# A change to a kernel

A Trainium2 kernel in raw Bass. Each change is traced through the code before it is run; then its result is given, and at the end why.

## The inputs

The reference program's inputs, by name, type and shape:

~~~text
x: float32 [128, 64, 512]
adj: bool [128, 64, 64]
L0_gnn_ln1_g: float32 [512]
L0_gnn_ln1_b: float32 [512]
L0_gnn_ln2_g: float32 [512]
L0_gnn_ln2_b: float32 [512]
L0_gnn_Wq: float32 [512, 512]
L0_gnn_bq: float32 [512]
L0_gnn_Wk: float32 [512, 512]
L0_gnn_bk: float32 [512]
L0_gnn_Wv: float32 [512, 512]
L0_gnn_bv: float32 [512]
L0_gnn_Wo: float32 [512, 512]
L0_gnn_bo: float32 [512]
L0_gnn_W1: float32 [512, 2048]
L0_gnn_b1: float32 [2048]
L0_gnn_W2: float32 [2048, 512]
L0_gnn_b2: float32 [512]
~~~

## The kernel

This version passes the check below. Parts that the changes do not touch are left out, as marked.

~~~python
from contextlib import ExitStack
import concourse.bass as bass
from concourse import mybir
F32 = mybir.dt.float32
F32R = mybir.dt.float32r
U8 = mybir.dt.uint8
ALU = mybir.AluOpType
ACT = mybir.ActivationFunctionType
AX = mybir.AxisListType
P = 128
GRAPHS, NODES, HID = 128, 64, 512
HEADS = 8
HD = HID // HEADS
FF = 4 * HID
TOKENS = GRAPHS * NODES
KC = HID // P
FC = FF // P
TILES = 4
GT = TILES * P
NG = TOKENS // GT
EPS = 1e-5
SCALE = HD ** -0.5
NEG = -1.0e9 / SCALE
UNITS = 3 * KC
ORDER = [("S", 0), ("U", 0), ("U", 1), ("S", 1), ("U", 2), ("P", 0), ("U", 3), ("S", 2), ("O", 0), ("U", 4),
         ("P", 1), ("U", 5), ("S", 3), ("W", 0), ("U", 6), ("O", 1), ("P", 2), ("U", 7), ("W", 1), ("O", 2),
         ("U", 8), ("P", 3), ("U", 9), ("W", 2), ("U", 10), ("O", 3), ("U", 11),
         ("T", 0), ("T", 1), ("T", 2), ("T", 3), ("W", 3)]
LIN = 4
def kinds_of(g):
    if not isinstance(g, int):
        return "SUPOWT"
    return "SPOW" * (g >= 0) + "U" * (0 <= g + 1 < NG) + "T" * (g + 2 < NG)
def order_of(g):
    return [(k, n) for k, n in ORDER if k in kinds_of(g)]
def lin_uses(g):
    return [(g, k, n) for k, n in order_of(g) if k in "UTOW"]
def ring_place(g, kind, n):
    if isinstance(g, int):
        uses = [u for i in range(-2, g + 1) for u in lin_uses(i)]
        at = uses.index((g, kind, n))
        return at % LIN, uses[at - LIN] if at >= LIN else None
    uses = lin_uses(g)
    at = [u[1:] for u in uses].index((kind, n))
    assert len(uses) % LIN == 0 and len(lin_uses(-2) + lin_uses(-1) + lin_uses(0)) % LIN == 0
    return at % LIN, uses[at - LIN] if at >= LIN else (g - 1, *uses[at - LIN][1:])
def bank_of(g, kind, n):
    return ring_place(g, kind, n)[0]
def wait(eng, sem, value):
    if not isinstance(value, int) or value > 0:
        eng.wait_ge(sem, value)
def is_first(g):
    return isinstance(g, int) and g == 0
def is_last(g):
    return isinstance(g, int) and g == NG - 1
# ... lines 56 to 63 left out
WCH = 8
PIECES = [(1, 0)] + [p for c in range(1, WCH) for p in ((1, c), (2, c - 1))] + [(2, WCH - 1)]
RAW = 3
HR = 4
LAG = 2
def adj_layer(nc, x_dram, adj, ln1_g, ln1_b, ln2_g, ln2_b, wq, bq, wk, bk, wv, bv, wo, bo, w1, b1, w2, b2, out_dram):
    x1_dram = nc.dram_tensor("x1_scratch", (TOKENS, HID), F32, kind="Internal").ap()
# ... lines 71 to 75 left out
    with ctx:
        def placer(stack):
            return lambda name, shape, dt=F32: stack.enter_context(nc.sbuf_tensor(name, shape, dt))
        def sem(name):
            return ctx.enter_context(nc.semaphore(name))
        sb = placer(ctx)
        ident = sb("ident", [P, P])
        minus_half = sb("minus_half", [P, TILES])
        cols = sb("cols", [P, 4, KC])
        mlp_cols = sb("mlp_cols", [P, 2, KC])
        b1_cols = sb("b1_cols", [P, FC])
# ... lines 87 to 137 left out
        with ExitStack() as phase:
            lin = [phase.enter_context(nc.psum_tensor(f"lin{i}", [P, GT], F32)) for i in range(LIN)]
            ps_scores = phase.enter_context(nc.psum_tensor("ps_scores", [P, 2, HEADS, NODES], F32))
            ps_probT = phase.enter_context(nc.psum_tensor("ps_probT", [P, 2, KC, P], F32))
        with ExitStack() as phase:
            ps_out = [phase.enter_context(nc.psum_tensor(f"ps_out{i}", [P, HID], F32)) for i in range(TILES)]
            ps_t = [phase.enter_context(nc.psum_tensor(f"ps_t{i}", [P, GT], F32)) for i in range(2)]
            ps_h = [phase.enter_context(nc.psum_tensor(f"ps_h{i}", [P, GT], F32)) for i in range(2)]
        raw_w = [qT[1][:, :, :], v[1][:, :, :], softmax.rearrange("p s b h n -> p (s b) (h n)"), qT[1][:, :, :]]
# ... lines 147 to 149 left out
        xres_loaded = [sem(f"xres_loaded{i}") for i in range(2)]
        x1_stored = [sem(f"x1_stored{i}") for i in range(2)]
        w_loaded, w_hi_done, w_lo_done = ([sem(f"w{c}_{s}") for c in "qkvo"] for s in ("loaded", "hi_done", "lo_done"))
        cols_loaded, rows_loaded = sem("cols_loaded"), sem("rows_loaded")
        filled, ident_done, k_zeroed, probT_zeroed = sem("filled"), sem("ident_done"), sem("k_zeroed"), sem("probT_zeroed")
        stats_done, moments_done, var_done = sem("stats_done"), sem("moments_done"), sem("var_done")
        rstd_done, zn_done, t_done = sem("rstd_done"), sem("zn_done"), sem("t_done")
        nx_done, nx_hi_done, nx_split = sem("nx_done"), sem("nx_hi_done"), sem("nx_split")
        u_done, q_done, k_done, v_done = sem("u_done"), sem("q_done"), sem("k_done"), sem("v_done")
        s_done, neg_filled, masked, max_done = sem("s_done"), sem("neg_filled"), sem("masked"), sem("max_done")
        shifted, exp_done, sum_done, inv_done = sem("shifted"), sem("exp_done"), sem("sum_done"), sem("inv_done")
        prob_done, pt_done, probT_done = sem("prob_done"), sem("pt_done"), sem("probT_done")
        o_done, att_hi_done, att_split = sem("o_done"), sem("att_hi_done"), sem("att_split")
        mask_passed, fill_passed, stats_passed = sem("mask_passed"), sem("fill_passed"), sem("stats_passed")
        proj_done, xres_biased, x1_done = sem("proj_done"), sem("xres_biased"), sem("x1_done")
# ... lines 165 to 185 left out
        def _(sp):
            def load_x(g, par):
                wait(sp, t_done, KC * (g - 1))
                sp.dma_start(x[par][:, :, :], x_groups[g]).then_inc(x_loaded[par], 16)
            def load_mask(g, par):
                with nc.allow_non_contiguous_dma(reason="rows of 64 flags"):
                    sp.dma_start(mask[:, par], adj_groups[g]).then_inc(mask_loaded[par], 16)
            def load_xres(g, t):
                wait(sp, x1_stored[t % 2], 16 * (2 * g + t // 2))
                sp.dma_start(xres[:, t % 2], x_tiles[g * TILES + t]).then_inc(xres_loaded[t % 2], 16)
            def store_x1(g, t):
                sp.wait_ge(x1_done, TILES * g + t + 1)
                sp.dma_start(x1_tiles[g * TILES + t], xres[:, t % 2]).then_inc(x1_stored[t % 2], 16)
            def body(g, par):
                if not isinstance(g, int) or g + 3 < NG:
                    load_x(g + 3, 1 - par)
                if "U" in kinds_of(g):
                    load_mask(g + 1, 1 - par)
                load_xres(g, 0)
                load_xres(g, 1)
                if is_last(g):
                    sp.wait_ge(u_done, UNITS * NG)
                    sp.wait_ge(proj_done, TILES * g)
                    load_x1(0, 0)
                    for n in range(RAW):
                        load_piece(n)
                store_x1(g, 0)
                load_xres(g, 2)
                store_x1(g, 1)
                load_xres(g, 3)
                store_x1(g, 2)
                store_x1(g, 3)
            def load_piece(n):
                wait(sp, piece_lo, n - RAW + 1)
                to, source, _, _ = piece_views(n)
                sp.dma_start(to, source).then_inc(raw_loaded[n % RAW], 16)
            def load_x1(g, par):
                wait(sp, out_stored[par], 32 * (g - par) if not isinstance(g, int) else 64 * (g // 2))
                sp.dma_start(x1[par][:, :, :], x1_groups[g]).then_inc(x1_loaded[par], 16)
            def mlp_body(g, par):
                if not isinstance(g, int) or g + 1 < NG:
                    load_x1(g + 1, 1 - par)
                if is_first(g):
                    for n in range(RAW, len(PIECES)):
                        load_piece(n)
                for t in range(TILES):
                    sp.wait_ge(out_done, TILES * g + t + 1)
                    sp.dma_start(out_tiles[g * TILES + t], x1[par][:, t, :]).then_inc(out_stored[par], 16)
            for t in range(TILES):
                sp.dma_start(x[0][:, t, :], x_tiles[t]).then_inc(x0_loaded[t], 16)
            for i, w in enumerate((wq, wk, wv)):
                sp.dma_start(raw_w[i], w.rearrange("(c p) n -> p c n", p=P)).then_inc(w_loaded[i], 16)
            load_x(1, 1)
            load_mask(0, 0)
            sp.wait_ge(w_lo_done[0], 1)
            sp.dma_start(raw_w[3], wo.rearrange("(c p) n -> p c n", p=P)).then_inc(w_loaded[3], 16)
            load_x(2, 0)
            body(0, 0)
# ... lines 244 to 248 left out
            for i in range(2):
                sp.wait_ge(x1_stored[i], 16 * 2 * NG)
            sp.dma_start(b2_all[:, :], b2.partition_broadcast(P)).then_inc(b2_loaded, 16)
            mlp_body(0, 0)
            with sp.Fori(1, NG - 2, 2) as g:
# ... lines 254 to 259 left out
        def _(pool):
# ... lines 261 to 265 left out
            def rstd_of(g):
                pool.wait_ge(var_done, g + 1)
                pool.tensor_tensor(rstd[:, :], var_eps[:, :], minus_half[:, :], ALU.pow).then_inc(rstd_done, 1)
# ... lines 269 to 274 left out
            def body(g):
                fill_neg(g, 0)
                fill_neg(g, 1)
                bias_xres(g, 0)
                bias_xres(g, 1)
                fill_neg(g, 2)
                if "T" in kinds_of(g):
                    rstd_of(g + 2)
                fill_neg(g, 3)
                if is_last(g):
                    mlp_rstd(0)
                    split_lo(0)
                    split_lo(1)
                bias_xres(g, 2)
                bias_xres(g, 3)
            def mlp_rstd(g):
                pool.wait_ge(mlp_var_done, g + 1)
                pool.tensor_tensor(rstd[:, :], var_eps[:, :], minus_half[:, :], ALU.pow).then_inc(mlp_rstd_done, 1)
            def bias_x1(g, par, t):
                pool.wait_ge(mlp_zn_done, TILES * g + t + 1)
                pool.tensor_tensor(x1[par][:, t, :], x1[par][:, t, :], b2_all[:, :], ALU.add).then_inc(x1_biased, 1)
            def split_lo(n):
                pool.wait_ge(piece_hi, n + 1)
                source, _, hi, lo = piece_views(n)
                pool.tensor_tensor(lo, source, hi.bitcast(F32), ALU.subtract).then_inc(piece_lo, 1)
            def mlp_ln(g, par):
                mlp_rstd(g)
                for t in range(TILES):
                    bias_x1(g, par, t)
            for par in range(2):
                pool.memset(kT[par][:, :, :, :, :, :], 0.0).then_inc(k_zeroed, 1)
            rstd_of(0)
            pool.wait_ge(w_hi_done[1], 1)
            pool.tensor_tensor(w_lo[1][:, :, :], raw_w[1], w_hi[1][:, :, :].bitcast(F32), ALU.subtract)\
                .then_inc(w_lo_done[1], 1)
            for par in range(2):
                pool.memset(probT[:, par], 0.0).then_inc(probT_zeroed, 1)
            rstd_of(1)
            pool.wait_ge(rows_loaded, 16 * 2)
            pool.wait_ge(w_lo_done[2], 1)
            body(0)
            with pool.Fori(1, NG - 4, 2) as g:
                body(g)
                body(g + 1)
            for g in range(NG - 3, NG):
                body(g)
            pool.wait_ge(b2_loaded, 16)
            for m in range(FC):
                if m + LAG < len(PIECES):
# ... lines 324 to 333 left out
        @block.scalar
        def _(act):
            with nc.allow_non_contiguous_dma(reason="one value per channel"):
                for to, b in ((cols[:, 0], ln1_g), (cols[:, 1], ln1_b), (cols[:, 2], bq), (cols[:, 3], bk),
                              (mlp_cols[:, 0], ln2_g), (mlp_cols[:, 1], ln2_b), (b1_cols[:, :], b1)):
                    act.dma_start(to, b.rearrange("(c p) -> p c", p=P)).then_inc(cols_loaded, 16)
            def weight_hi(i):
                act.wait_ge(w_loaded[i], 16)
                act.activation(w_hi[i][:, :, :], raw_w[i], ACT.Copy).then_inc(w_hi_done[i], 1)
            def affine(g, k, bank):
                act.wait_ge(t_done, KC * g + k + 1)
                wait(act, nx_split, KC * g + k - 1)
                act.activation(nxT[:, k % 2], lin[bank][:, :], ACT.Identity, scale=cols[:, 0, k:k + 1],
                               bias=cols[:, 1, k:k + 1]).then_inc(nx_done, 1)
            def take_q(g, par, m, bank):
                act.wait_ge(u_done, UNITS * g + 3 * m + 1)
                act.activation(qT[par][:, m, :], lin[bank][:, :], ACT.Identity,
                               bias=cols[:, 2, m:m + 1]).then_inc(q_done, 1)
            def take_k(g, par, m, bank):
                act.wait_ge(u_done, UNITS * g + 3 * m + 2)
                for h in range(2):
                    rows = slice(h * HD, (h + 1) * HD)
                    act.activation(kT[par][rows, :, m, :, h, :],
                                   lin[bank][rows, :].rearrange("p (t a n) -> p t a n", a=2, n=NODES), ACT.Identity,
                                   bias=cols[rows, 3, m:m + 1]).then_inc(k_done, 1)
            def exponent(g, t):
                act.wait_ge(shifted, TILES * g + t + 1)
                wait(act, prob_done, TILES * g + t - 1)
                act.activation(expd[:, t % 2], scores[:, t % 2], ACT.Exp, scale=SCALE).then_inc(exp_done, 1)
            def take_probT(g, t):
                act.wait_ge(pt_done, TILES * g + t + 1)
                wait(act, o_done, TILES * g + t - 1)
                for h in range(2):
                    for a in range(2):
                        act.activation(probT[a * NODES:(a + 1) * NODES, t % 2, :, h, a, :],
                                       ps_probT[h * NODES:(h + 1) * NODES, t % 2, :, a * NODES:(a + 1) * NODES],
                                       ACT.Copy).then_inc(probT_done, 1)
            def att_hi(g, t):
                act.wait_ge(o_done, TILES * g + t + 1)
                wait(act, proj_done, TILES * g + t - 1)
                act.activation(attT_hi[:, t % 2], lin[bank_of(g, "O", t)][:, :], ACT.Copy)\
                   .then_inc(att_hi_done, 1)
            def body(g, par):
                def unit(j):
                    if "U" in kinds_of(g):
                        take = take_q if j % 3 == 0 else take_k
                        take(g + 1, 1 - par, j // 3, bank_of(g, "U", j))
                unit(0)
                exponent(g, 0)
                unit(1)
                exponent(g, 1)
                take_probT(g, 0)
                unit(3)
                if is_last(g):
                    split_hi(0)
                exponent(g, 2)
                att_hi(g, 0)
                unit(4)
                take_probT(g, 1)
                exponent(g, 3)
                if is_last(g):
                    split_hi(1)
                unit(6)
                att_hi(g, 1)
                take_probT(g, 2)
                unit(7)
                att_hi(g, 2)
                take_probT(g, 3)
                unit(9)
                unit(10)
                if is_last(g):
                    for k in range(KC):
                        mlp_affine(0, k)
                att_hi(g, 3)
                if "T" in kinds_of(g):
                    for k in range(KC):
                        affine(g + 2, k, bank_of(g, "T", k))
            def split_hi(n):
                act.wait_ge(raw_loaded[n % RAW], 16 * (n // RAW + 1))
                source, _, hi, _ = piece_views(n)
                act.activation(hi, source, ACT.Copy).then_inc(piece_hi, 1)
            def mlp_affine(g, k):
                act.wait_ge(mlp_t_done, KC * g + k + 1)
                wait(act, mlp_nx_split, KC * g + k - 1)
                act.activation(mlp_nxT[:, k % 2], ps_t[k % 2][:, :], ACT.Identity, scale=mlp_cols[:, 0, k:k + 1],
                               bias=mlp_cols[:, 1, k:k + 1]).then_inc(mlp_nx_done, 1)
            def mlp_body(g):
                for m in range(FC):
# ... lines 422 to 424 left out
                    act.activation(hT[:, m % 2], ps_h[m % 2][:, :], ACT.Gelu,
                                   bias=b1_cols[:, m:m + 1]).then_inc(gelu_done, 1)
                    if is_first(g) and m == 0:
                        act.wait_ge(proj_done, TILES * NG)
                        act.wait_ge(x1_done, TILES * NG)
                    act.wait_ge(gelu_done, n + 1)
                    wait(act, down_done, n - HR + 1)
# ... lines 432 to 438 left out
                    for k in range(KC):
                        mlp_affine(g + 1, k)
            weight_hi(0)
            act.wait_ge(cols_loaded, 16 * 7)
            affine(0, 0, bank_of(-2, "T", 0))
            affine(0, 1, bank_of(-2, "T", 1))
            weight_hi(1)
            affine(0, 2, bank_of(-2, "T", 2))
            affine(0, 3, bank_of(-2, "T", 3))
            weight_hi(2)
            act.dma_start(bv_all[:, :], bv.partition_broadcast(P)).then_inc(rows_loaded, 16)
            act.dma_start(bo_all[:, :], bo.partition_broadcast(P)).then_inc(rows_loaded, 16)
            act.wait_ge(k_zeroed, 2)
            for m in range(KC):
                take_q(0, 0, m, bank_of(-1, "U", 3 * m))
                take_k(0, 0, m, bank_of(-1, "U", 3 * m + 1))
            weight_hi(3)
            for k in range(KC):
                affine(1, k, bank_of(-1, "T", k))
            for i in range(4):
                act.wait_ge(w_lo_done[i], 1)
            body(0, 0)
            with act.Fori(1, NG - 4, 2) as g:
                body(g, 1)
                body(g + 1, 0)
            for g in range(NG - 3, NG):
                body(g, g % 2)
            mlp_body(0)
            with act.Fori(1, NG - 2, 2) as g:
                mlp_body(g)
                mlp_body(g + 1)
            mlp_body(NG - 1)
        @block.vector
        def _(dve):
            def weight_lo(i):
                dve.wait_ge(w_hi_done[i], 1)
                dve.tensor_tensor(w_lo[i][:, :, :], raw_w[i], w_hi[i][:, :, :].bitcast(F32),
                                  ALU.subtract).then_inc(w_lo_done[i], 1)
            def ln_stats(g, par, t):
                if is_first(g):
                    dve.wait_ge(x0_loaded[t], 16)
                elif t == 0:
                    dve.wait_ge(x_loaded[par], 8 * (g + par))
                dve.bn_stats(stats[:, t, :], x[par][:, t, :]).then_inc(stats_done, 1)
# ... lines 483 to 488 left out
            def ln_norm(g, par, t):
                dve.wait_ge(rstd_done, g + 1)
                dve.tensor_scalar(x[par][:, t, :], x[par][:, t, :], moments[:, t, 0:1], rstd[:, t:t + 1],
                                  ALU.subtract, ALU.mult).then_inc(zn_done, 1)
            def split_nx(g, k):
                dve.wait_ge(nx_done, KC * g + k + 1)
                wait(dve, u_done, UNITS * g)
                dve.tensor_copy(nxT_hi[:, k], nxT[:, k % 2]).then_inc(nx_hi_done, 1)
                dve.wait_ge(nx_hi_done, KC * g + k + 1)
                dve.tensor_tensor(nxT_lo[:, k], nxT[:, k % 2], nxT_hi[:, k].bitcast(F32),
                                  ALU.subtract).then_inc(nx_split, 1)
            def take_v(g, par, t, bank):
                dve.wait_ge(u_done, UNITS * g + 3 * t + 3)
                dve.tensor_tensor(v[par][:, t, :], lin[bank][:, :], bv_all[:, :], ALU.add).then_inc(v_done, 1)
            def mask_and_shift(g, par, t):
                n = TILES * g + t
                if t == 0:
                    dve.wait_ge(mask_loaded[par], 8 * (g - par) + 16)
                dve.wait_ge(neg_filled, n + 1)
                wait_apart(dve, s_done, n + 1, mask_passed)
                flags = mask[:, par, t, :].unsqueeze(1).broadcast_to((P, HEADS, NODES))
                dve.copy_predicated(scores[:, t % 2], flags, ps_scores[:, t % 2]).then_inc(masked, 1)
                dve.wait_ge(masked, n + 1)
                dve.tensor_reduce(row_max[:, :], scores[:, t % 2], AX.X, ALU.max).then_inc(max_done, 1)
                dve.wait_ge(max_done, n + 1)
                dve.tensor_tensor(scores[:, t % 2], scores[:, t % 2],
                                  row_max[:, :].unsqueeze(2).broadcast_to((P, HEADS, NODES)),
                                  ALU.subtract).then_inc(shifted, 1)
            def normalise(g, t):
                n = TILES * g + t
                dve.wait_ge(exp_done, n + 1)
                dve.tensor_reduce(row_sum[:, :], expd[:, t % 2], AX.X, ALU.add).then_inc(sum_done, 1)
                dve.wait_ge(sum_done, n + 1)
                dve.reciprocal(row_inv[:, :], row_sum[:, :]).then_inc(inv_done, 1)
                dve.wait_ge(inv_done, n + 1)
                wait(dve, pt_done, n - 1)
                dve.tensor_tensor(prob[:, t % 2], expd[:, t % 2],
                                  row_inv[:, :].unsqueeze(2).broadcast_to((P, HEADS, NODES)),
                                  ALU.mult).then_inc(prob_done, 1)
            def att_lo(g, t):
                bank = bank_of(g, "O", t)
                n = TILES * g + t
                dve.wait_ge(att_hi_done, n + 1)
                dve.tensor_tensor(attT_lo[:, t % 2], lin[bank][:, :], attT_hi[:, t % 2].bitcast(F32),
                                  ALU.subtract).then_inc(att_split, 1)
            def residual(g, t):
                bank = bank_of(g, "W", t)
                n = TILES * g + t
                dve.wait_ge(proj_done, n + 1)
                dve.wait_ge(xres_biased, n + 1)
                dve.tensor_tensor(xres[:, t % 2], lin[bank][:, :], xres[:, t % 2], ALU.add).then_inc(x1_done, 1)
            def body(g, par):
                def unit_v(t):
                    if "U" in kinds_of(g):
                        take_v(g + 1, 1 - par, t, bank_of(g, "U", 3 * t + 2))
                ln = "T" in kinds_of(g)
                mask_and_shift(g, par, 0)
# ... lines 546 to 552 left out
                    ln_stats(g + 2, par, 2)
                    ln_stats(g + 2, par, 3)
                    ln_var(g + 2)
                if is_last(g):
                    for n in range(TILES):
                        mlp_ln_stats(0, 0, n)
                    mlp_ln_var(0)
                normalise(g, 1)
                mask_and_shift(g, par, 2)
                att_lo(g, 0)
# ... lines 563 to 570 left out
                    ln_norm(g + 2, par, 2)
                    ln_norm(g + 2, par, 3)
                att_lo(g, 1)
                if is_last(g):
                    for n in range(TILES):
                        mlp_ln_norm(0, 0, n)
                normalise(g, 3)
                residual(g, 1)
                att_lo(g, 2)
                unit_v(2)
                residual(g, 2)
                if is_last(g):
                    for k in range(KC):
                        mlp_split_nx(0, k)
                att_lo(g, 3)
                unit_v(3)
                if ln:
                    for k in range(KC):
                        split_nx(g + 2, k)
                residual(g, 3)
            def mlp_ln_stats(g, par, t):
                if t == 0:
                    dve.wait_ge(x1_loaded[par], 8 * (g - par) + 16)
                dve.bn_stats(stats[:, t, :], x1[par][:, t, :]).then_inc(mlp_stats_done, 1)
            def mlp_ln_var(g):
                wait_apart(dve, mlp_stats_done, TILES * (g + 1), mlp_stats_passed)
                for t in range(TILES):
                    dve.bn_aggr(moments[:, t, :], stats[:, t, :]).then_inc(mlp_moments_done, 1)
                dve.wait_ge(mlp_moments_done, TILES * (g + 1))
                dve.tensor_scalar(var_eps[:, :], moments[:, :, 1], EPS, None, ALU.add).then_inc(mlp_var_done, 1)
            def mlp_ln_norm(g, par, t):
                dve.wait_ge(mlp_rstd_done, g + 1)
                wait(dve, mlp_t_done, KC * g)
                dve.tensor_scalar(zn[:, t, :], x1[par][:, t, :], moments[:, t, 0:1], rstd[:, t:t + 1],
                                  ALU.subtract, ALU.mult).then_inc(mlp_zn_done, 1)
            def mlp_split_nx(g, k):
                dve.wait_ge(mlp_nx_done, KC * g + k + 1)
                wait(dve, up_done, FC * g)
                dve.tensor_copy(mlp_nxT_hi[:, k], mlp_nxT[:, k % 2]).then_inc(mlp_nx_hi_done, 1)
                dve.wait_ge(mlp_nx_hi_done, KC * g + k + 1)
                dve.tensor_tensor(mlp_nxT_lo[:, k], mlp_nxT[:, k % 2], mlp_nxT_hi[:, k].bitcast(F32),
                                  ALU.subtract).then_inc(mlp_nx_split, 1)
            def mlp_body(g, par):
                more = not isinstance(g, int) or g + 1 < NG
                for m in range(FC):
                    dve.wait_ge(h_hi_done, FC * g + m + 1)
                    dve.tensor_tensor(hT_lo[:, m % HR], hT[:, m % 2], hT_hi[:, m % HR].bitcast(F32),
                                      ALU.subtract).then_inc(h_split, 1)
                    if more and 3 <= m < 3 + TILES:
                        mlp_ln_stats(g + 1, 1 - par, m - 3)
                    if more and m == 3 + TILES:
                        mlp_ln_var(g + 1)
                    if more and 9 <= m < 9 + TILES:
                        mlp_ln_norm(g + 1, 1 - par, m - 9)
                if more:
                    for k in range(KC):
                        mlp_split_nx(g + 1, k)
                dve.wait_ge(down_done, FC * (g + 1))
                for t in range(TILES):
                    dve.wait_ge(x1_biased, TILES * g + t + 1)
                    dve.tensor_tensor(x1[par][:, t, :], ps_out[t][:, :], x1[par][:, t, :], ALU.add)\
                       .then_inc(out_done, 1)
            for g in range(2):
# ... lines 634 to 636 left out
                for t in range(TILES):
                    ln_norm(g, g, t)
                if g == 0:
                    weight_lo(0)
                    for k in range(KC):
                        split_nx(0, k)
                    weight_lo(2)
            dve.wait_ge(rows_loaded, 16 * 2)
            for t in range(TILES):
                take_v(0, 0, t, bank_of(-1, "U", 3 * t + 2))
            weight_lo(3)
            for k in range(KC):
                split_nx(1, k)
            dve.wait_ge(w_lo_done[1], 1)
            dve.wait_ge(probT_zeroed, 2)
            body(0, 0)
            with dve.Fori(1, NG - 4, 2) as g:
                body(g, 1)
                body(g + 1, 0)
            for g in range(NG - 3, NG):
                body(g, g % 2)
            mlp_body(0, 0)
            with dve.Fori(1, NG - 2, 2) as g:
                mlp_body(g, 1)
                mlp_body(g + 1, 0)
            mlp_body(NG - 1, 1)
        @block.tensor
        def _(pe):
            def take_bank(g, kind, n):
                bank, last = ring_place(g, kind, n)
                if last is not None:
                    i, kind, n = last
                    which = {"U": (q_done, k_done, v_done)[n % 3], "T": nx_done, "O": att_split, "W": x1_done}[kind]
                    if kind == "U":
                        per = 2 if n % 3 == 1 else 1
                        pe.wait_ge(which, per * (KC * (i + 1) + n // 3 + 1))
                    elif kind == "T":
                        pe.wait_ge(which, KC * (i + 2) + n + 1)
                    else:
                        pe.wait_ge(which, TILES * i + n + 1)
                return lin[bank]
            def transposes(g, par, k, bank):
                pe.wait_ge(zn_done, TILES * (g + 1))
                for t in range(TILES):
                    mm = pe.transpose(bank[:, t * P:(t + 1) * P], x[par][:, t, k * P:(k + 1) * P], ident[:, :])
                mm.then_inc(t_done, 1)
            def unit(g, j, bank):
                m, which = j // 3, j % 3
                if is_first(g) and m == 0:
                    pe.wait_ge(w_lo_done[which], 1)
                for c in range(KC):
                    if j == 0:
                        pe.wait_ge(nx_split, KC * g + c + 1)
                    nx = (nxT_hi[:, c, :], nxT_lo[:, c, :])
                    if which < 2:
                        lhs = tuple(w[which][:, c, m * P:(m + 1) * P] for w in (w_hi, w_lo))
                        rhs = nx
                    else:
                        lhs = tuple(n[:, m * P:(m + 1) * P] for n in nx)
                        rhs = tuple(w[2][:, c, :] for w in (w_hi, w_lo))
                    mm = split3(pe, bank[:, :], lhs, rhs, c == 0, c == KC - 1)
                mm.then_inc(u_done, 1)
            def score(g, par, t):
                n = TILES * g + t
# ... lines 701 to 704 left out
                for m in range(KC):
                    for a in range(2):
                        mm = pe.matmul(ps_scores[a * NODES:(a + 1) * NODES, t % 2, 2 * m:2 * m + 2, :],
                                       qT[par][:, m, t * P + a * NODES:t * P + (a + 1) * NODES],
                                       kT[par][:, t, m, a, :, :], start=True, stop=True)
                mm.then_inc(s_done, 1)
            def prob_transposes(g, t):
                n = TILES * g + t
                pe.wait_ge(prob_done, n + 1)
                wait(pe, probT_done, 4 * (n - 1))
                for m in range(KC):
                    mm = pe.transpose(ps_probT[:, t % 2, m, :], prob[:, t % 2, 2 * m:2 * m + 2, :], ident[:, :])
                mm.then_inc(pt_done, 1)
            def attend(g, par, t, bank):
                pe.wait_ge(probT_done, 4 * (TILES * g + t + 1))
                if t == 0:
                    pe.wait_ge(v_done, TILES * (g + 1))
                for h in range(HEADS):
                    rows = slice((h % 2) * HD, (h % 2 + 1) * HD)
                    mm = pe.matmul(bank[rows, (h // 2) * P:(h // 2 + 1) * P], v[par][:, t, h * HD:(h + 1) * HD],
                                   probT[:, t % 2, h // 2, h % 2, :, :], start=True, stop=True)
                mm.then_inc(o_done, 1)
            def project(g, t, bank):
                if is_first(g) and t == 0:
                    pe.wait_ge(w_lo_done[3], 1)
                pe.wait_ge(att_split, TILES * g + t + 1)
                for c in range(KC):
                    mm = split3(pe, bank[:, :], tuple(a[:, t % 2, c * P:(c + 1) * P] for a in (attT_hi, attT_lo)),
                                tuple(w[3][:, c, :] for w in (w_hi, w_lo)), c == 0, c == KC - 1)
                mm.then_inc(proj_done, 1)
            def body(g, par):
                for kind, n in order_of(g):
                    if kind == "S":
                        score(g, par, n)
                    elif kind == "P":
                        prob_transposes(g, n)
                        if is_last(g) and n == TILES - 1:
                            pe.wait_ge(masked, TILES * NG)
                            mlp_transposes(0)
                    elif kind == "U":
                        unit(g + 1, n, take_bank(g, "U", n))
                    elif kind == "O":
                        attend(g, par, n, take_bank(g, "O", n))
                    elif kind == "W":
                        project(g, n, take_bank(g, "W", n))
                    else:
                        transposes(g + 2, par, n, take_bank(g, "T", n))
            def mlp_transposes(g, chunks=range(KC)):
                pe.wait_ge(mlp_zn_done, TILES * (g + 1))
                for k in chunks:
                    wait(pe, mlp_nx_done, KC * g + k - 1)
                    for t in range(TILES):
                        mm = pe.transpose(ps_t[k % 2][:, t * P:(t + 1) * P], zn[:, t, k * P:(k + 1) * P],
                                          ident[:, :])
                    mm.then_inc(mlp_t_done, 1)
            def up(g, m):
                n = FC * g + m
                wait(pe, gelu_done, n - 1)
                if is_first(g) and m % 2 == 0:
                    pe.wait_ge(piece_lo, PIECES.index((1, m // 2)) + 1)
                for c in range(KC):
                    if m == 0:
                        pe.wait_ge(mlp_nx_split, KC * g + c + 1)
                    mm = split3(pe, ps_h[m % 2][:, :], tuple(w[:, c, m * P:(m + 1) * P] for w in (w1_hi, w1_lo)),
                                (mlp_nxT_hi[:, c, :], mlp_nxT_lo[:, c, :]), c == 0, c == KC - 1)
                mm.then_inc(up_done, 1)
            def down(g, m):
                pe.wait_ge(h_split, FC * g + m + 1)
                if m == 0:
                    wait(pe, out_done, TILES * g)
                if m == 0 and is_first(g):
                    pe.wait_ge(x1_done, TILES * NG)
                if is_first(g) and m % 2 == 0:
                    pe.wait_ge(piece_lo, PIECES.index((2, m // 2)) + 1)
                for t in range(TILES):
                    mm = split3(pe, ps_out[t][:, :], tuple(h[:, m % HR, t * P:(t + 1) * P] for h in (hT_hi, hT_lo)),
                                (w2_hi[:, m, :], w2_lo[:, m, :]), m == 0, m == FC - 1)
                mm.then_inc(down_done, 1)
            def mlp_body(g):
                for m in range(FC):
                    up(g, m)
                    if m >= LAG and m < FC - 1:
                        down(g, m - LAG)
                more = not isinstance(g, int) or g + 1 < NG
                if more:
                    mlp_transposes(g + 1, (0, 1))
                down(g, FC - 3)
                if more:
                    mlp_transposes(g + 1, (2, 3))
                down(g, FC - 2)
                down(g, FC - 1)
            pe.wait_ge(ident_done, 1)
            body(-2, 0)
            body(-1, 1)
            body(0, 0)
            with pe.Fori(1, NG - 4, 2) as g:
                body(g, 1)
                body(g + 1, 0)
            for g in range(NG - 3, NG):
                body(g, g % 2)
            pe.wait_ge(probT_done, 4 * TILES * NG)
            mlp_body(0)
            with pe.Fori(1, NG - 2, 2) as g:
# ... lines 808 to 810 left out
_INS = ["x", "adj"] + [f"L0_gnn_{n}" for n in ("ln1_g", "ln1_b", "ln2_g", "ln2_b", "Wq", "bq", "Wk", "bk", "Wv", "bv",
                                               "Wo", "bo", "W1", "b1", "W2", "b2")]
def kernel(**inputs):
# ... lines 814 to 818 left out
    for name in _INS:
# ... lines 820 to 823 left out
        args.append(nc.dram_tensor(f"in_{name}", a.shape, mybir.dt.from_np(a.dtype), kind="ExternalInput").ap())
    out = nc.dram_tensor("out", (TOKENS, HID), F32, kind="ExternalOutput").ap()
# ... lines 826 to 829 left out
~~~

## The check

Each version is built for the chip and then run in the instruction-level simulator with its race detector on. The run must end, and the outputs must be finite and agree with the reference within bounds. A version can fail by a data race, a semaphore race, a deadlock, NaN or inf, wrong values, a read of memory that it has not written, or a refusal by the build. The simulator fills memory that was never written with NaN and refuses most reads of bytes that still belong to an earlier tile. The race detector takes semaphore waits and drains, with what follows from them, as order. Queue order serves between TensorE's matmuls and transposes, except in the row-tile case below; on another engine it does not order a compute instruction's write after an earlier compute instruction's read, whatever the distance. It also counts as data races, when nothing orders them, two engines on one PSUM bank and 32-partition quadrant, reads included; two matmuls from different row tiles of one tiling mode into one bank and quadrant; and two Pool instructions in which different Q7 cores both read or both write the same 16 partitions, the cores being counted from each operand's start partition. A wait on an engine's compute instruction covers its earlier compute instructions. Most reads of SBUF or PSUM bytes last written under another tensor's name are refused, padding included.

## Change 1, to the kernel above

~~~diff
--- before.py
+++ after.py
@@ -26,15 +26,30 @@
          ("P", 1), ("U", 5), ("S", 3), ("W", 0), ("U", 6), ("O", 1), ("P", 2), ("U", 7), ("W", 1), ("O", 2),
          ("U", 8), ("P", 3), ("U", 9), ("W", 2), ("U", 10), ("O", 3), ("U", 11),
          ("T", 0), ("T", 1), ("T", 2), ("T", 3), ("W", 3)]
+FIRST_UNITS = [3 * m + which for which in range(3) for m in range(KC)]
+LATE_UNITS = [3 * t + 2 for t in range(TILES)]
+LAST_ORDER = [("S", 0), ("L", 2), ("S", 1), ("L", 5), ("P", 0), ("S", 2), ("L", 8), ("O", 0), ("P", 1), ("S", 3),
+              ("L", 11), ("W", 0), ("O", 1), ("P", 2), ("W", 1), ("O", 2), ("P", 3), ("M", 0), ("M", 1),
+              ("W", 2), ("M", 2), ("M", 3), ("O", 3), ("F", 0), ("W", 3)]
 LIN = 4
 def kinds_of(g):
     if not isinstance(g, int):
         return "SUPOWT"
     return "SPOW" * (g >= 0) + "U" * (0 <= g + 1 < NG) + "T" * (g + 2 < NG)
 def order_of(g):
-    return [(k, n) for k, n in ORDER if k in kinds_of(g)]
+    if isinstance(g, int) and g == -1:
+        return [("U", j) for j in FIRST_UNITS] + [(k, n) for k, n in ORDER if k == "T"]
+    if is_last(g):
+        return LAST_ORDER
+    late = LATE_UNITS if isinstance(g, int) and g == NG - 2 else []
+    return [(k, n) for k, n in ORDER if k in kinds_of(g) and not (k == "U" and n in late)]
+def units_through(g, j):
+    order = FIRST_UNITS if is_first(g) else list(range(UNITS))
+    if is_last(g):
+        order = [i for i in order if i not in LATE_UNITS] + LATE_UNITS
+    return UNITS * g + order.index(j) + 1
 def lin_uses(g):
-    return [(g, k, n) for k, n in order_of(g) if k in "UTOW"]
+    return [(g, k, n) for k, n in order_of(g) if k in "UTOWL"]
 def ring_place(g, kind, n):
     if isinstance(g, int):
         uses = [u for i in range(-2, g + 1) for u in lin_uses(i)]
@@ -150,7 +165,7 @@
         xres_loaded = [sem(f"xres_loaded{i}") for i in range(2)]
         x1_stored = [sem(f"x1_stored{i}") for i in range(2)]
         w_loaded, w_hi_done, w_lo_done = ([sem(f"w{c}_{s}") for c in "qkvo"] for s in ("loaded", "hi_done", "lo_done"))
-        cols_loaded, rows_loaded = sem("cols_loaded"), sem("rows_loaded")
+        cols_loaded, rows_loaded, mlp_cols_loaded = sem("cols_loaded"), sem("rows_loaded"), sem("mlp_cols_loaded")
         filled, ident_done, k_zeroed, probT_zeroed = sem("filled"), sem("ident_done"), sem("k_zeroed"), sem("probT_zeroed")
         stats_done, moments_done, var_done = sem("stats_done"), sem("moments_done"), sem("var_done")
         rstd_done, zn_done, t_done = sem("rstd_done"), sem("zn_done"), sem("t_done")
@@ -204,7 +219,6 @@
                 load_xres(g, 0)
                 load_xres(g, 1)
                 if is_last(g):
-                    sp.wait_ge(u_done, UNITS * NG)
                     sp.wait_ge(proj_done, TILES * g)
                     load_x1(0, 0)
                     for n in range(RAW):
@@ -237,7 +251,7 @@
                 sp.dma_start(raw_w[i], w.rearrange("(c p) n -> p c n", p=P)).then_inc(w_loaded[i], 16)
             load_x(1, 1)
             load_mask(0, 0)
-            sp.wait_ge(w_lo_done[0], 1)
+            sp.wait_ge(w_lo_done[0], 2)
             sp.dma_start(raw_w[3], wo.rearrange("(c p) n -> p c n", p=P)).then_inc(w_loaded[3], 16)
             load_x(2, 0)
             body(0, 0)
@@ -301,12 +315,17 @@
                 mlp_rstd(g)
                 for t in range(TILES):
                     bias_x1(g, par, t)
-            for par in range(2):
+            def zero_kT(par):
                 pool.memset(kT[par][:, :, :, :, :, :], 0.0).then_inc(k_zeroed, 1)
+            def weight_lo(i, part):
+                pool.wait_ge(w_hi_done[i], 1)
+                pool.tensor_tensor(w_lo[i][:, part, :], raw_w[i][:, part], w_hi[i][:, part, :].bitcast(F32),
+                                   ALU.subtract).then_inc(w_lo_done[i], 1)
+            zero_kT(0)
             rstd_of(0)
-            pool.wait_ge(w_hi_done[1], 1)
-            pool.tensor_tensor(w_lo[1][:, :, :], raw_w[1], w_hi[1][:, :, :].bitcast(F32), ALU.subtract)\
-                .then_inc(w_lo_done[1], 1)
+            weight_lo(0, slice(KC // 2, KC))
+            weight_lo(1, slice(0, KC))
+            zero_kT(1)
             for par in range(2):
                 pool.memset(probT[:, par], 0.0).then_inc(probT_zeroed, 1)
             rstd_of(1)
@@ -334,9 +353,8 @@
         @block.scalar
         def _(act):
             with nc.allow_non_contiguous_dma(reason="one value per channel"):
-                for to, b in ((cols[:, 0], ln1_g), (cols[:, 1], ln1_b), (cols[:, 2], bq), (cols[:, 3], bk),
-                              (mlp_cols[:, 0], ln2_g), (mlp_cols[:, 1], ln2_b), (b1_cols[:, :], b1)):
-                    act.dma_start(to, b.rearrange("(c p) -> p c", p=P)).then_inc(cols_loaded, 16)
+                for i, b in enumerate((ln1_g, ln1_b, bq, bk)):
+                    act.dma_start(cols[:, i], b.rearrange("(c p) -> p c", p=P)).then_inc(cols_loaded, 16)
             def weight_hi(i):
                 act.wait_ge(w_loaded[i], 16)
                 act.activation(w_hi[i][:, :, :], raw_w[i], ACT.Copy).then_inc(w_hi_done[i], 1)
@@ -346,11 +364,11 @@
                 act.activation(nxT[:, k % 2], lin[bank][:, :], ACT.Identity, scale=cols[:, 0, k:k + 1],
                                bias=cols[:, 1, k:k + 1]).then_inc(nx_done, 1)
             def take_q(g, par, m, bank):
-                act.wait_ge(u_done, UNITS * g + 3 * m + 1)
+                act.wait_ge(u_done, units_through(g, 3 * m))
                 act.activation(qT[par][:, m, :], lin[bank][:, :], ACT.Identity,
                                bias=cols[:, 2, m:m + 1]).then_inc(q_done, 1)
             def take_k(g, par, m, bank):
-                act.wait_ge(u_done, UNITS * g + 3 * m + 2)
+                act.wait_ge(u_done, units_through(g, 3 * m + 1))
                 for h in range(2):
                     rows = slice(h * HD, (h + 1) * HD)
                     act.activation(kT[par][rows, :, m, :, h, :],
@@ -384,15 +402,11 @@
                 exponent(g, 1)
                 take_probT(g, 0)
                 unit(3)
-                if is_last(g):
-                    split_hi(0)
                 exponent(g, 2)
                 att_hi(g, 0)
                 unit(4)
                 take_probT(g, 1)
                 exponent(g, 3)
-                if is_last(g):
-                    split_hi(1)
                 unit(6)
                 att_hi(g, 1)
                 take_probT(g, 2)
@@ -401,13 +415,29 @@
                 take_probT(g, 3)
                 unit(9)
                 unit(10)
-                if is_last(g):
-                    for k in range(KC):
-                        mlp_affine(0, k)
                 att_hi(g, 3)
                 if "T" in kinds_of(g):
                     for k in range(KC):
                         affine(g + 2, k, bank_of(g, "T", k))
+            def last_body(g):
+                exponent(g, 0)
+                exponent(g, 1)
+                take_probT(g, 0)
+                exponent(g, 2)
+                att_hi(g, 0)
+                take_probT(g, 1)
+                exponent(g, 3)
+                act.wait_ge(u_done, UNITS * NG)
+                split_hi(0)
+                att_hi(g, 1)
+                take_probT(g, 2)
+                split_hi(1)
+                att_hi(g, 2)
+                take_probT(g, 3)
+                act.wait_ge(mlp_cols_loaded, 16 * 3)
+                for k in range(KC):
+                    mlp_affine(0, k)
+                att_hi(g, 3)
             def split_hi(n):
                 act.wait_ge(raw_loaded[n % RAW], 16 * (n // RAW + 1))
                 source, _, hi, _ = piece_views(n)
@@ -439,30 +469,34 @@
                     for k in range(KC):
                         mlp_affine(g + 1, k)
             weight_hi(0)
-            act.wait_ge(cols_loaded, 16 * 7)
-            affine(0, 0, bank_of(-2, "T", 0))
-            affine(0, 1, bank_of(-2, "T", 1))
+            act.wait_ge(cols_loaded, 16 * 4)
+            for k in range(KC):
+                affine(0, k, bank_of(-2, "T", k))
             weight_hi(1)
-            affine(0, 2, bank_of(-2, "T", 2))
-            affine(0, 3, bank_of(-2, "T", 3))
-            weight_hi(2)
             act.dma_start(bv_all[:, :], bv.partition_broadcast(P)).then_inc(rows_loaded, 16)
             act.dma_start(bo_all[:, :], bo.partition_broadcast(P)).then_inc(rows_loaded, 16)
-            act.wait_ge(k_zeroed, 2)
+            with nc.allow_non_contiguous_dma(reason="one value per channel"):
+                for to, b in ((mlp_cols[:, 0], ln2_g), (mlp_cols[:, 1], ln2_b), (b1_cols[:, :], b1)):
+                    act.dma_start(to, b.rearrange("(c p) -> p c", p=P)).then_inc(mlp_cols_loaded, 16)
+            weight_hi(2)
             for m in range(KC):
                 take_q(0, 0, m, bank_of(-1, "U", 3 * m))
+            weight_hi(3)
+            act.wait_ge(k_zeroed, 1)
+            for m in range(KC):
                 take_k(0, 0, m, bank_of(-1, "U", 3 * m + 1))
-            weight_hi(3)
             for k in range(KC):
                 affine(1, k, bank_of(-1, "T", k))
             for i in range(4):
-                act.wait_ge(w_lo_done[i], 1)
+                act.wait_ge(w_lo_done[i], 2 if i == 0 else 1)
+            act.wait_ge(k_zeroed, 2)
             body(0, 0)
             with act.Fori(1, NG - 4, 2) as g:
                 body(g, 1)
                 body(g + 1, 0)
-            for g in range(NG - 3, NG):
+            for g in range(NG - 3, NG - 1):
                 body(g, g % 2)
+            last_body(NG - 1)
             mlp_body(0)
             with act.Fori(1, NG - 2, 2) as g:
                 mlp_body(g)
@@ -470,9 +504,9 @@
             mlp_body(NG - 1)
         @block.vector
         def _(dve):
-            def weight_lo(i):
+            def weight_lo(i, part):
                 dve.wait_ge(w_hi_done[i], 1)
-                dve.tensor_tensor(w_lo[i][:, :, :], raw_w[i], w_hi[i][:, :, :].bitcast(F32),
+                dve.tensor_tensor(w_lo[i][:, part, :], raw_w[i][:, part], w_hi[i][:, part, :].bitcast(F32),
                                   ALU.subtract).then_inc(w_lo_done[i], 1)
             def ln_stats(g, par, t):
                 if is_first(g):
@@ -498,7 +532,7 @@
                 dve.tensor_tensor(nxT_lo[:, k], nxT[:, k % 2], nxT_hi[:, k].bitcast(F32),
                                   ALU.subtract).then_inc(nx_split, 1)
             def take_v(g, par, t, bank):
-                dve.wait_ge(u_done, UNITS * g + 3 * t + 3)
+                dve.wait_ge(u_done, units_through(g, 3 * t + 2))
                 dve.tensor_tensor(v[par][:, t, :], lin[bank][:, :], bv_all[:, :], ALU.add).then_inc(v_done, 1)
             def mask_and_shift(g, par, t):
                 n = TILES * g + t
@@ -539,7 +573,7 @@
                 dve.tensor_tensor(xres[:, t % 2], lin[bank][:, :], xres[:, t % 2], ALU.add).then_inc(x1_done, 1)
             def body(g, par):
                 def unit_v(t):
-                    if "U" in kinds_of(g):
+                    if ("U", 3 * t + 2) in order_of(g):
                         take_v(g + 1, 1 - par, t, bank_of(g, "U", 3 * t + 2))
                 ln = "T" in kinds_of(g)
                 mask_and_shift(g, par, 0)
@@ -553,10 +587,6 @@
                     ln_stats(g + 2, par, 2)
                     ln_stats(g + 2, par, 3)
                     ln_var(g + 2)
-                if is_last(g):
-                    for n in range(TILES):
-                        mlp_ln_stats(0, 0, n)
-                    mlp_ln_var(0)
                 normalise(g, 1)
                 mask_and_shift(g, par, 2)
                 att_lo(g, 0)
@@ -571,22 +601,48 @@
                     ln_norm(g + 2, par, 2)
                     ln_norm(g + 2, par, 3)
                 att_lo(g, 1)
-                if is_last(g):
-                    for n in range(TILES):
-                        mlp_ln_norm(0, 0, n)
                 normalise(g, 3)
                 residual(g, 1)
                 att_lo(g, 2)
                 unit_v(2)
                 residual(g, 2)
-                if is_last(g):
-                    for k in range(KC):
-                        mlp_split_nx(0, k)
                 att_lo(g, 3)
                 unit_v(3)
                 if ln:
                     for k in range(KC):
                         split_nx(g + 2, k)
+                residual(g, 3)
+            def last_body(g, par):
+                def late_v(t):
+                    take_v(g, par, t, bank_of(g, "L", 3 * t + 2))
+                mask_and_shift(g, par, 0)
+                normalise(g, 0)
+                late_v(0)
+                mask_and_shift(g, par, 1)
+                late_v(1)
+                normalise(g, 1)
+                mask_and_shift(g, par, 2)
+                late_v(2)
+                att_lo(g, 0)
+                normalise(g, 2)
+                mask_and_shift(g, par, 3)
+                late_v(3)
+                for t in range(TILES):
+                    mlp_ln_stats(0, 0, t)
+                mlp_ln_var(0)
+                residual(g, 0)
+                att_lo(g, 1)
+                normalise(g, 3)
+                for t in range(TILES):
+                    mlp_ln_norm(0, 0, t)
+                att_lo(g, 2)
+                residual(g, 1)
+                mlp_split_nx(0, 0)
+                mlp_split_nx(0, 1)
+                mlp_split_nx(0, 2)
+                mlp_split_nx(0, 3)
+                residual(g, 2)
+                att_lo(g, 3)
                 residual(g, 3)
             def mlp_ln_stats(g, par, t):
                 if t == 0:
@@ -637,14 +693,14 @@
                 for t in range(TILES):
                     ln_norm(g, g, t)
                 if g == 0:
-                    weight_lo(0)
+                    weight_lo(0, slice(0, KC // 2))
                     for k in range(KC):
                         split_nx(0, k)
-                    weight_lo(2)
+                    weight_lo(2, slice(0, KC))
+            weight_lo(3, slice(0, KC))
             dve.wait_ge(rows_loaded, 16 * 2)
             for t in range(TILES):
                 take_v(0, 0, t, bank_of(-1, "U", 3 * t + 2))
-            weight_lo(3)
             for k in range(KC):
                 split_nx(1, k)
             dve.wait_ge(w_lo_done[1], 1)
@@ -653,8 +709,9 @@
             with dve.Fori(1, NG - 4, 2) as g:
                 body(g, 1)
                 body(g + 1, 0)
-            for g in range(NG - 3, NG):
+            for g in range(NG - 3, NG - 1):
                 body(g, g % 2)
+            last_body(NG - 1, 1)
             mlp_body(0, 0)
             with dve.Fori(1, NG - 2, 2) as g:
                 mlp_body(g, 1)
@@ -666,8 +723,10 @@
                 bank, last = ring_place(g, kind, n)
                 if last is not None:
                     i, kind, n = last
-                    which = {"U": (q_done, k_done, v_done)[n % 3], "T": nx_done, "O": att_split, "W": x1_done}[kind]
-                    if kind == "U":
+                    which = {"U": (q_done, k_done, v_done)[n % 3], "L": v_done, "T": nx_done, "O": att_split, "W": x1_done}[kind]
+                    if kind == "L":
+                        pe.wait_ge(v_done, KC * i + n // 3 + 1)
+                    elif kind == "U":
                         per = 2 if n % 3 == 1 else 1
                         pe.wait_ge(which, per * (KC * (i + 1) + n // 3 + 1))
                     elif kind == "T":
@@ -683,7 +742,7 @@
             def unit(g, j, bank):
                 m, which = j // 3, j % 3
                 if is_first(g) and m == 0:
-                    pe.wait_ge(w_lo_done[which], 1)
+                    pe.wait_ge(w_lo_done[which], 2 if which == 0 else 1)
                 for c in range(KC):
                     if j == 0:
                         pe.wait_ge(nx_split, KC * g + c + 1)
@@ -738,9 +797,15 @@
                         score(g, par, n)
                     elif kind == "P":
                         prob_transposes(g, n)
-                        if is_last(g) and n == TILES - 1:
+                    elif kind == "M":
+                        if n == 0:
                             pe.wait_ge(masked, TILES * NG)
-                            mlp_transposes(0)
+                        mlp_transposes(0, (n,))
+                    elif kind == "F":
+                        pe.wait_ge(probT_done, 4 * (TILES * NG - 1))
+                        up(0, 0)
+                    elif kind == "L":
+                        unit(g, n, take_bank(g, "L", n))
                     elif kind == "U":
                         unit(g + 1, n, take_bank(g, "U", n))
                     elif kind == "O":
@@ -782,7 +847,8 @@
                 mm.then_inc(down_done, 1)
             def mlp_body(g):
                 for m in range(FC):
-                    up(g, m)
+                    if not (is_first(g) and m == 0):
+                        up(g, m)
                     if m >= LAG and m < FC - 1:
                         down(g, m - LAG)
                 more = not isinstance(g, int) or g + 1 < NG
@@ -794,7 +860,13 @@
                 down(g, FC - 2)
                 down(g, FC - 1)
             pe.wait_ge(ident_done, 1)
-            body(-2, 0)
+            for t in range(TILES):
+                pe.wait_ge(zn_done, t + 1)
+                for k in range(KC):
+                    mm = pe.transpose(lin[bank_of(-2, "T", k)][:, t * P:(t + 1) * P], x[0][:, t, k * P:(k + 1) * P],
+                                      ident[:, :])
+                    if t == TILES - 1:
+                        mm.then_inc(t_done, 1)
             body(-1, 1)
             body(0, 0)
             with pe.Fori(1, NG - 4, 2) as g:
~~~

### Trace

1. Hunks in diff order.
 - Tables: `FIRST_UNITS`, `LATE_UNITS`, `LAST_ORDER`, `units_through`. `order_of` changes for g = -1, NG-2 and NG-1, and `lin_uses` gains "L". This touches the ring over the four `lin` banks.
 - `mlp_cols_loaded` is a new semaphore.
 - SP: the `u_done` wait before `load_x1(0, 0)` is removed, and `w_lo_done[0]` is awaited at 2.
 - Pool: `zero_kT` is split in two, and `weight_lo` on Pool does half of `w_lo[0]` and all of `w_lo[1]`.
 - ACT: column loads are split, the prologue is reordered, `take_q`/`take_k` thresholds use `units_through`, and `last_body` is added.
 - DVE: `weight_lo` takes a part, `take_v` thresholds change, `last_body` is added, and `weight_lo(3)` moves before `take_v`.
 - PE: `take_bank` handles L, `unit` waits for 2 on weight 0, kinds M, F and L are added, `up(0, 0)` moves into the last body, and the prologue transposes go tile by tile.

2. Constants: TOKENS = 8192, GT = 512, NG = 16, KC = 4, UNITS = 12, TILES = 4. The last group is g = 15 with par 1, which agrees with `last_body(NG - 1, 1)`.

3. Prologue transposes. `pe.wait_ge(zn_done, t + 1)` meets `ln_norm(0, 0, t)`. Banks come from indices 0..3, so chunk k uses bank k. `t_done` rises on the four t = 3 transposes, giving 1..4. Affine k waits for k+1, and that instruction covers the three earlier ones into bank k. `load_x(2, 0)` waits for `t_done` 4, after all reads of `x[0]`. Columns are disjoint and nothing accumulates. Closed.

4. Group -1 ring. Indices 4..19 hold U0,3,6,9 / U1,4,7,10 / U2,5,8,11 / T0..3, each four on banks 0..3. U0 waits for `nx_done` 1; U1 for `q_done` 1; U2 for `k_done` 2; T0 for `v_done` 1. `take_q` waits for `u_done` 1..4, `take_k` for 5..8, `take_v` for 9..12, matching PE order. Closed.

5. Are the raw weight slots still safe? `raw_w[0]` and `raw_w[3]` are both `qT[1]`. Halves of `w_lo[0]` come from DVE (chunks 0..1) and Pool (2..3), each with one increment. SP waits for 2 before loading wo, and PE and ACT also ask for 2, so neither increment alone can meet a wait. Pool reads only SBUF. `raw_w[1]` is `v[1]`; DVE waits for `w_lo_done[1]` before `body(0, 0)`. `raw_w[2]` is read before Pool passes `w_lo_done[2]`. Closed.

6. Can the prologue lock? DVE's `weight_lo(3)` waits for ACT's `weight_hi(3)`, which follows four `take_q`. Those need units 0,3,6,9, hence `nx_split` 4 and both halves of `w_lo[0]`, all issued before it. Unit 1 needs Pool's `weight_lo(1)`, which needs `weight_hi(1)` after four affines; affine 3 needs `nx_split` 2, issued in DVE's g = 0 pass. No cycle appears in the printed lines.

7. kT zeroing: ACT waits for `k_zeroed` 1 before writing `kT[0]`, and for 2 before `body(0, 0)` writes `kT[1]`. Both increments are Pool's, in order. Column loads: 4 × 16 before the first affine, 3 × 16 before `mlp_affine`. The later Gelu bias read is behind that same wait.

8. Middle trips. A symbolic group has 24 uses, and 4 + 16 + 24 = 44; both divide by 4, so the asserts hold. For groups 1..14 `units_through` gives 12g + j + 1, as before.

9. Group 14. Base is 44 + 13·24 = 356, bank 0. Uses are U0,U1,U3,O0,U4,W0,U6,O1,U7,W1,O2,U9,W2,U10,O3,W3, sixteen in all. `units_through(15, j)` for j = 0,1,3,4,6,7,9,10 gives 181..188, in PE order. `unit_v` is skipped through the `order_of` test. So `v_done` stands at 4·15 = 60 when group 15 begins.

10. Group 15 ring. Base 372, bank 0: L2 b0, L5 b1, L8 b2, O0 b3, L11 b0, W0 b1, O1 b2, W1 b3, O2 b0, W2 b1, O3 b2, W3 b3. Waits: L2 on `x1_done` 59, L5 on `k_done` 128, L8 on `att_split` 60, O0 on `x1_done` 60, all finished by group 14. L11 waits for `v_done` 61, W0 for 62, O1 for 63, O2 for 64. The bank reuse is sound.

11. Does `attend` tolerate late V tiles? It has no hunk; the line offset is +59 both before and after it. It still reads `if t == 0: pe.wait_ge(v_done, TILES * (g + 1))`. For ("O", 0) of g = 15 the value is 64. `LAST_ORDER` places that entry after L 2, L 5 and L 8, but before ("L", 11).

12. Who can bring `v_done` to 64? Only `take_v` increments it. Late tiles 0, 1, 2 give 61, 62, 63 after `u_done` 189, 190, 191. `late_v(3)` waits for `units_through(15, 11)` = 180 + 12 = 192. The 192nd increment is the last matmul of L11, which sits on PE behind the blocked wait. PE waits for DVE's fourth `take_v`, and that waits for PE's L11. The Trainium skill's page "Debugging Trainium Hangs" names an unsatisfiable set of semaphore waits as such a cause.

13. Could another engine free it? ACT's `last_body` stops at `att_hi(g, 0)`, needing `o_done` 61. DVE passes `late_v(2)`, then stops at `att_lo(g, 0)`, which needs that same ACT step. Neither adds to `v_done` or `u_done`. The cycle holds on every schedule.

14. Remaining places. F waits for `probT_done` 4·63, so tile 2's read of the first `ps_probT` half is over; tile 3 uses the other half, and `up(0, 0)` writes `ps_h[0]`. M0 waits for `masked` 64 before `ps_t`. These close.
 The removed SP wait now lets `load_x1(0, 0)` and raw pieces land before late V units. ACT's `act.wait_ge(u_done, UNITS * NG)` protects the split outputs, but whether the DMA destinations overlap `nxT_hi` or the V weights rests on left-out placement and `piece_views`; no finding.

15. Weighing: the only certain fault is in step 12. The prologue and first fifteen groups trace through. An alias race from step 14 is possible but unsupported. The forecast is a hang in the last attention group, at PE's wait for `v_done` 64.

Verdict before the run: it deadlocks (chance of passing: 3 in 100).

### Result

The version deadlocked.

~~~text
DeadlockException: Deadlock detected!
simulate(): machine quiescent with 45 timeline(s) still parked — deadlock:
  core 0 I-1265: parked on SemWait { wait: SyncWait { sync_type: semaphore, id: 155, ant_name: Some("o_done"), wait_mode: sem_ge_imm, wait_value: Some(61), wait_reg: None }, receive_overhead_ns: 4 }
  core 0 I-263: parked on SemWait { wait: SyncWait { sync_type: semaphore, id: 163, ant_name: Some("x1_done"), wait_mode: sem_ge_imm, wait_value: Some(61), wait_reg: None }, receive_overhead_ns: 0 }
  core 0 I-2695: parked on SemWait { wait: SyncWait { sync_type: semaphore, id: 156, ant_name: Some("att_hi_done"), wait_mode: sem_ge_imm, wait_value: Some(61), wait_reg: None }, receive_overhead_ns: 7 }
  core 0 I-5218: parked on SemWait { wait: SyncWait { sync_type: semaphore, id: 143, ant_name: Some("v_done"), wait_mode: sem_ge_imm, wait_value: Some(64), wait_reg: None }, receive_overhead_ns: 29 }
[cut]
~~~

## Trying a fix

Steps 11 to 13 found this fault: the parked `v_done` wait for 64 is `attend`'s before ("L", 11), and `o_done` 61 and `att_hi_done` 61 hang behind it. A repair must let the last group's `attend` wait only for the V tile that it reads.

~~~diff
--- before.py
+++ after.py
@@ -777,5 +777,7 @@
             def attend(g, par, t, bank):
                 pe.wait_ge(probT_done, 4 * (TILES * g + t + 1))
-                if t == 0:
+                if is_last(g):
+                    pe.wait_ge(v_done, TILES * g + t + 1)
+                elif t == 0:
                     pe.wait_ge(v_done, TILES * (g + 1))
                 for h in range(HEADS):
~~~

In group 15 the four `attend` calls now wait for 61, 62, 63 and 64. Tile 0 needs only L2, already issued, so PE can reach L11 and free `late_v(3)`. Each call still waits for the tile of `v[1]` it reads. The printed waits after it close. The main risk is the removed `u_done` wait on SP: an overlap of the early loads with late operands in left-out placement would now show as a race. Chance of passing: 80 in 100.

The patched version passed the check.

The run confirms that the patch cures the fault; the patched version was not run on a chip. In group 15 the calls now wait for 61, 62, 63 and 64, and no extra order is added: the other groups keep their single wait, and the last group's late V units stay where change 1 put them. Nothing of the change is given up. Dropping the `u_done` wait on SP was not tested alone.

## Why change 1 failed

The deciding rule is that instructions behind a wait on one engine do not run until the wait is met, so a wait must not count an increment that only a later instruction of the same queue makes possible. The code and the message show it. In the original kernel all V units of group 15 stood in group 14, so 64 could always be reached. A chip would hang too (not run), by the cause that step 12 takes from the Trainium skill.

The trace in hindsight. The forecast was right. Steps 11 and 12 decided it and hold, and step 13 named the ACT and DVE stops that the message prints. Recounted, group 14 starts at index 356 with sixteen ring uses, group 15 at 372, and the late units give 189 to 192.

Step 14 left open whether dropping `sp.wait_ge(u_done, UNITS * NG)` races; that rested on left-out placement and `piece_views`. The patched version does not restore the wait and passed, which settles the doubt for the check, not for a chip.

To carry over. When producer units move to a later place in the in-order queue that also holds their consumer, recompute every cumulative wait of the consumer, including unchanged helper code, and check that each increment it counts can come without any instruction behind that wait in the queue.
